# A change to a kernel

A Trainium2 kernel in raw Bass. Each change is traced through the code before it is run; then its result is given, and at the end why.

## The inputs

The reference program's inputs, by name, type and shape:

~~~text
x: float32 [32, 128, 2048]
cond_128: float32 [32, 128]
fside_S_0: float32 [128]
L0_cond_weight: float32 [128, 32, 9]
L0_cond_c_weight: float32 [128, 128]
L1_cond_W0: float32 [128, 128]
L1_cond_b0: float32 [128]
L1_cond_W1: float32 [128, 128]
L1_cond_b1: float32 [128]
L1_cond_W2: float32 [128, 8]
L1_cond_b2: float32 [8]
L1_cond_weight: float32 [8, 128, 128, 1]
L1_cond_bias_k: float32 [8, 128]
L2_cond_W0: float32 [128, 128]
L2_cond_b0: float32 [128]
L2_cond_W1: float32 [128, 128]
L2_cond_b1: float32 [128]
L2_cond_W2: float32 [128, 8]
L2_cond_b2: float32 [8]
L2_cond_weight: float32 [8, 128, 128, 1]
L2_cond_bias_k: float32 [8, 128]
L3_cond_weight: float32 [128, 32, 9]
L3_cond_c_weight: float32 [128, 128]
~~~

## The kernel

This version passes the check below. Parts that the changes do not touch are left out, as marked.

~~~python
from contextlib import ExitStack
import concourse.bass as bass
from concourse import mybir
F32 = mybir.dt.float32
F32R = mybir.dt.float32r
ALU = mybir.AluOpType
ACT = mybir.ActivationFunctionType
AX = mybir.AxisListType
N, C, L = 32, 128, 2048
G = 4
GC = C // G
TAPS, PAD = 9, 4
PH = C // GC
S = L // PH
BLK = 64
ROWS = S // BLK
ROW = (ROWS + 2) * BLK
PLAIN = 1
SHIFTS = TAPS + PH - 1
TURNS = 3 * SHIFTS
ORDER = [*range(PH, 2 * PH), *range(PH), *range(2 * PH, SHIFTS)]
WHOLE = [*range(PH, 2 * PH), PH - 1, 2 * PH]
PARTIAL = PH - 1
FIRST_MIXED = 2
FIRST_FULL_Z = 1
FIRST_PAIRED = 3
K = 8
D = 128
DMA = 16
ACT_OUT = 3
RELAY = G * DMA
SQ = 32
RUNS = 4
FINE = 5
ATT = 2 * K
BIAS = 2 * G + 1
MIXED = K + 1
SAMPLES = N // G
PLANED = 2
def conditioned_residual_kernel(nc, x, cond, side, conv0_w, ctx0_w, mix1, mix2, conv3_w, ctx3_w, out):
    ctx = ExitStack()
    with ctx:
        def sb(name, shape, dt=F32):
            return ctx.enter_context(nc.sbuf_tensor(name, shape, dt))
        def sem(name):
            return ctx.enter_context(nc.semaphore(name))
# ... lines 47 to 77 left out
        bias_last = sb("bias_last", [C, 1])
        ident = sb("ident", [C, C])
# ... lines 80 to 88 left out
        columns = [o0[:, 576 + C * l:704 + C * l] for l in range(2)]
# ... lines 90 to 114 left out
        ps = ctx.enter_context(nc.psum_tensor("ps", [C, 8, 512], F32))
# ... lines 116 to 198 left out
        z_full_edged = sem("z_full_edged")
        bias_last_in = sem("bias_last_in")
        before_last_evac = sem("before_last_evac")
        before_last_turned = sem("before_last_turned")
        before_last_out = sem("before_last_out")
        last_stored = sem("last_stored")
        plain_ends = sem("plain_ends")
        far_zeroed = sem("far_zeroed")
        conv3_done = sem("conv3_done")
        out_act = sem("out_act")
        out_dve = sem("out_dve")
        out_relaid = sem("out_relaid")
        out_woven = sem("out_woven")
        last_conv_done = sem("last_conv_done")
        last_evac = [sem(f"last_evac{h}") for h in range(2)]
        last_turned = [sem(f"last_turned{h}") for h in range(2)]
        last_out = [sem(f"last_out{h}") for h in range(2)]
        out_stored = [sem(f"out_stored{i}") for i in range(2)]
        block = ctx.enter_context(nc.Block())
        def wait(eng, s, value):
            if not isinstance(value, int) or value > 0:
                eng.wait_ge(s, value)
        class Step:
            def __init__(self, half, parity):
                self.half, self.parity, self.i = half, parity, 2 * half + parity
            def has(self, d):
                return not isinstance(self.half, int) or 0 <= self.i + d < N
            def at(self, i):
                return isinstance(self.half, int) and self.i == i
            def par(self, d):
                return (self.parity + d) % 2
            def pair(self, d):
                return self.half + (self.parity + d) // 2
        LOOP = (2, (N - 2) // 2)
        ALL = [Step(i // 2, i % 2) for i in range(N + 1)]
        def bank(t, d):
            return G * t.par(d)
        def fine(t, d):
            return t.has(d) and not (isinstance(t.half, int) and t.i + d < FINE)
        def prod_at(t, d):
            if t.at(-d):
                return ps[:, 6:7, 384:512]
            if t.at(1 - d):
                return ps[:, 0:1, 0:C]
            if t.at(2 - d):
                return ps[:, G:G + 1, 0:C]
            return ps[:, bank(t, d - 1):bank(t, d - 1) + G, 0:2 * C if fine(t, d) else C]
        def planes(buf, s):
            return buf[:, PH * s.start:PH * s.stop].rearrange("c (s p) -> c p s", p=PH)
        def half(h):
            return slice(h * S // 2, (h + 1) * S // 2)
        def rows_half(buf, h):
            return buf.rearrange("c p (a b) -> c p a b", a=ROWS)[:, :, :, h * BLK // 2:(h + 1) * BLK // 2]
        def x_half(buf, h):
            return buf[:, h * L // 2:(h + 1) * L // 2].rearrange("c (b a p) -> c p a b", p=PH, a=ROWS)
        def plain(t, d):
            return isinstance(t.half, int) and (t.i + d < PLAIN or t.i + d == N - 1)
        def home(t, d):
            return slice(1, S + 1) if plain(t, d) else slice(BLK, BLK + S)
        def edges(buf, above=slice(0, PH), below=slice(0, PH)):
            v = buf[:, :, :].rearrange("c p (a b) -> c p a b", b=BLK)
            return ((v[:, above, 0, 1:BLK], v[:, above, ROWS, 0:BLK - 1]),
                    (v[:, below, ROWS + 1, 0:BLK - 1], v[:, below, 1, 1:BLK]))
        def mixed(t, d):
            return not isinstance(t.half, int) or t.i + d >= FIRST_MIXED
        def split_buffer(t, d):
            return 1 if t.at(1 - d) else 0
        def paired_x(t, d):
            return not isinstance(t.half, int) or FIRST_PAIRED <= t.i + d < N - 1
        def paired_z(t, d):
            return not isinstance(t.half, int) or FIRST_PAIRED - 1 <= t.i + d < N - 1
        def pair_partitions(m):
            return slice(C // 2 * m, C // 2 * m + C // 2)
        def split_edges(t, d, buf):
            return edges(buf, slice(PH - 1, PH), slice(0, 1)) if mixed(t, d) else edges(buf)
        def full_z(t, d):
            return not isinstance(t.half, int) or FIRST_FULL_Z <= t.i + d < N - 1
        def full_edges(buf):
            return edges(buf, slice(0, PARTIAL), slice(1, PH))
        def x_order(t, d, buf):
            return buf.rearrange("c (s p) -> c p s", p=PH) if plain(t, d) else \
                buf.rearrange("c (b a p) -> c p a b", p=PH, a=ROWS)
        def row_order(t, d, buf):
            return buf if plain(t, d) else buf.rearrange("c p (a b) -> c p a b", a=ROWS)
        z_last = (x_hi[0], x_lo[0])
        def z_home(t, d):
            return z_last if t.at(N - 1 - d) else (z_hi, z_lo)
        PARTS = (slice(0, S // 2), slice(S // 2, S))
        last_mid = x_full[0][:, :, :].rearrange("c p s -> c (p s)")[:, 0:L].rearrange("c (g s) -> c g s", g=G)
        before_last_x, last_x = x_in[0], x_in[1]
        def turned_bank(h):
            return G * h
        def turned(h):
            k = turned_bank(h)
            return ps[:, k:k + PH, 0:PARTS[h].stop - PARTS[h].start].rearrange("c p s -> c s p")
        def in_order(buf, part):
            return buf[:, PH * part.start:PH * part.stop].rearrange("c (s p) -> c s p", p=PH)
        def phase_columns(w, l, p):
            return w[l][:, p:p + TAPS, GC * p:GC * p + GC]
        def rows(r):
            return slice(GC * r, GC * r + GC)
        def first_part(p, h):
            return mix_w[0][rows(p), :, h, :].bitcast(F32), prod[:, h, :].bitcast(F32)
        def spreads(t, d):
            return RELAY * (t.pair(d) + t.par(d))
        @block.sync
        def _(sp):
            def load_x(t, d):
                b = t.i + d
                if isinstance(b, int) and b - 2 < PLANED:
                    wait(sp, x_lo_done, b - 1)
                else:
                    sp.wait_ge(x_planed, b - 1 - PLANED)
                sp.dma_start(x_in[t.par(d)][:, :], x[b]).then_inc(x_loaded[t.par(d)], DMA)
            def relay_out(t, d, phases=range(PH)):
                b = t.i + d
                sp.wait_ge(out_act, ACT_OUT * (b + 1))
                sp.wait_ge(out_dve, (G - ACT_OUT) * (b + 1))
                wait(sp, out_woven, b)
                for p in phases:
                    sp.dma_start(out_planes[:, p, :], out_taps[rows(p), :, :]).then_inc(out_relaid, DMA)
            def pair_taps():
                sp.wait_ge(conv0_done, 2 * G)
                for l in range(1):
                    sp.wait_ge(taps_raw_step[l], 2)
                    for m in range(2):
                        for h in range(2):
                            sp.dma_start(taps_pair[l][m][h:C:2, :, :], taps_raw[l][pair_partitions(m), h:h + 2 * PH, :])\
                              .then_inc(taps_paired[l], DMA)
            def pair_x(t, d):
                b = t.i + d
                sp.wait_ge(x_full_edged, b + 1 - PLANED)
                sp.wait_ge(conv0_done, G * b)
                for m in range(2):
                    sp.dma_start(x_pair[:, m, :], x_full[t.par(d)][pair_partitions(m), 1:3, :]).then_inc(x_paired, DMA)
            def store(t, d):
                b = t.i + d
                sp.wait_ge(out_woven, b + 1)
                sp.dma_start(out[b].rearrange("(g o) x -> o g x", g=G), out_sb[t.par(d)][:, :]).then_inc(out_stored[t.par(d)], DMA)
            def spread_first():
                sp.wait_ge(prod_hi_done, 1)
                for p in range(2):
                    sp.dma_start(*first_part(p, 0)).then_inc(first_hi, DMA)
                sp.wait_ge(prod_lo_done, 1)
                for p in range(2):
                    sp.dma_start(*first_part(p, 1)).then_inc(first_lo, DMA)
            def spread_mix_w(t, d):
                b = t.i + d
                sp.wait_ge(prod_hi_done, b + 1)
                sp.wait_ge(prod_lo_done, b + 1)
                wait(sp, mix_done, PH * (b - 1))
                for p in range(PH):
                    sp.dma_start(mix_w[t.par(d)][rows(p), :, :, :].rearrange("o g h z -> o g (h z)").bitcast(F32),
                                 prod[:, :, :].rearrange("m h z -> m (h z)").bitcast(F32))\
                      .then_inc(mix_w_spread[t.par(d)], DMA)
            def one(t):
                if t.has(-2):
                    relay_out(t, -2)
                if t.has(3):
                    load_x(t, 3)
                if t.at(2):
                    spread_mix_w(t, 0)
                    pair_taps()
                if paired_x(t, 1):
                    pair_x(t, 1)
                if t.has(-2):
                    store(t, -2)
                if t.has(1) and not t.at(1):
                    spread_mix_w(t, 1)
# ... lines 368 to 372 left out
            sp.dma_start(mlp_rows[4:5, :], side.rearrange("(a c) -> a c", a=1)).then_inc(mlp_rows_in, DMA)
            for l, m in enumerate((mix1, mix2)):
                sp.dma_start(mlp_w[l][1], m[2]).then_inc(hidden_w_in[1], DMA)
            for l, w in enumerate((ctx0_w, ctx3_w)):
                sp.dma_start(ctx_in[l], w).then_inc(ctx_w_in[l], DMA)
            sp.dma_start(conv_in[1], conv3_w).then_inc(conv_w_in[1], DMA)
            sp.dma_start(mix2_in, mix2[6].rearrange("k o i -> o k i")).then_inc(mix2_arrived, DMA)
            sp.dma_start(mix1_w[:, :, :], mix1[6].rearrange("k o i -> o k i")).then_inc(mix1_arrived, DMA)
            sp.dma_start(x_in[1][:, :], x[1]).then_inc(x_loaded[1], DMA)
            zero = Step(0, 0)
            spread_first()
            load_x(zero, 2)
            load_x(zero, 3)
            spread_mix_w(zero, 1)
            for t in ALL[1:N]:
                one(t)
            sp.wait_ge(before_last_out, 2)
            sp.dma_start(out[N - 2], before_last_x[:, :]).then_inc(last_stored, DMA)
            for h, part in enumerate(PARTS):
                sp.wait_ge(last_out[h], 1)
                sp.dma_start(out[N - 1, :, PH * part.start:PH * part.stop], last_x[:, PH * part.start:PH * part.stop])\
                  .then_inc(last_stored, DMA)
            sp.wait_ge(out_stored[0], DMA * (N // 2 - 1))
            sp.wait_ge(out_stored[1], DMA * (N // 2 - 1))
            sp.wait_ge(last_stored, 3 * DMA)
        @block.gpsimd
        def _(pool):
            def plane_x(t, d):
                b = t.i + d
                pool.wait_ge(x_loaded[t.par(d)], DMA * (t.pair(d) + t.par(d)))
                pool.wait_ge(x_lo_done, b)
                pool.wait_ge(x_hi_done, b)
                pool.wait_ge(conv0_done, G * (b - 1))
                x = x_full[t.par(d)]
                pool.tensor_copy(row_order(t, d, x[:, :, home(t, d)]), x_order(t, d, x_in[t.par(d)][:, :])).then_inc(x_planed, 1)
                if not plain(t, d):
                    pool.wait_ge(x_planed, b + 1 - PLANED)
                    for o, i in full_edges(x):
                        last = pool.tensor_copy(o, i)
                    last.then_inc(x_full_edged, 1)
            def weave_out(t, d):
                b = t.i + d
                pool.wait_ge(out_relaid, RELAY * (b + 1))
                if b + 3 < N:
                    if fine(t, 1):
                        pool.wait_ge(mats_lo_done, 2 * (b + 3 - FINE + 1))
                    else:
                        pool.wait_ge(mats_step, 2 * K * (b + 4))
                wait(pool, out_stored[t.par(d)], DMA * t.pair(d))
                pool.tensor_copy(x_order(t, d, out_sb[t.par(d)][:, :]), row_order(t, d, out_planes[:, :, :]))\
                    .then_inc(out_woven, 1)
# ... lines 424 to 439 left out
            def one(t):
                if t.has(1):
                    plane_x(t, 1)
                if t.has(-2):
                    weave_out(t, -2)
            pool.memset(y_hi[:, 0, :].bitcast(F32), 0.0).then_inc(zeros_done, 1)
            pool.memset(ident[:, :], 0.0).then_inc(ident_step, 1)
            pool.wait_ge(ident_step, 1)
            pool.affine_select(out=ident[:, :], in_=ident[:, :], compare_op=ALU.not_equal, fill=1.0, base=0,
# ... lines 449 to 462 left out
            def spread_first():
                pool.wait_ge(prod_hi_done, 1)
                pool.dma_start(*first_part(PH - 1, 0)).then_inc(first_hi_pool, DMA)
                pool.wait_ge(prod_lo_done, 1)
                for p in range(2, PH):
                    pool.dma_start(*first_part(p, 1)).then_inc(first_lo_pool, DMA)
            def end_rows(i):
                pool.wait_ge(conv0_done, G * (i + 1))
                if i == N - 2:
                    for buf in (x_hi[0], x_lo[0]):
                        pool.memset(buf[:, :, S + 1:S + 2].bitcast(F32), 0.0).then_inc(plain_ends, 1)
                if i == N - 3:
                    pool.memset(x_full[i % 2][:, :, S + 1:S + 2], 0.0).then_inc(plain_ends, 1)
# ... lines 476 to 481 left out
            def bias_for_last():
                pool.wait_ge(bias_tab_done, 3)
                for g in range(G):
                    pool.dma_start(bias_last[rows(g), :], bias_tab[rows(0), N - 1, G + g:G + g + 1]).then_inc(bias_last_in, DMA)
            def end_row_z():
                pool.wait_ge(mix_done, PH * (N - 1) + 1)
                pool.memset(z_full[:, :, S + 1:S + 2], 0.0).then_inc(plain_ends, 1)
# ... lines 489 to 495 left out
        HALOS = 6
        FAR = 9
        @block.scalar
        def _(act):
            def high_x(t, d):
                b, p = t.i + d, split_buffer(t, d)
                act.wait_ge(x_planed, b + 1 - PLANED)
                act.wait_ge(conv0_done, G * b if b > PLANED else G)
                act.activation(x_hi[p][:, :, home(t, d)], x_full[t.par(d)][:, :, home(t, d)], ACT.Copy).then_inc(x_hi_done, 1)
                if not plain(t, d):
                    act.wait_ge(x_hi_done, b + 1)
                    for o, i in split_edges(t, d, x_hi[p]):
                        last = act.activation(o, i.bitcast(F32), ACT.Copy)
                    last.then_inc(x_hi_edged, 1)
            def edges_low_x(t, d):
                b, p = t.i + d, split_buffer(t, d)
                act.wait_ge(x_lo_done, b + 1)
                for o, i in split_edges(t, d, x_lo[p]):
                    last = act.activation(o, i.bitcast(F32), ACT.Copy)
                last.then_inc(x_lo_edged, 1)
            def edges_z(t):
                for z, done in ((z_hi, z_hi_done), (z_lo, z_lo_done)):
                    if z is z_lo and full_z(t, 0):
                        whole_z(t)
                    act.wait_ge(done, 2 * (t.i + 1))
                    for o, i in (edges(z, slice(PH - 1, PH), slice(0, 1)) if full_z(t, 0) else edges(z)):
                        last = act.activation(o, i.bitcast(F32), ACT.Copy)
                last.then_inc(z_edged, 1)
            def whole_z(t):
                b = t.i
                for h in range(2):
                    act.wait_ge(z_lo_done, 2 * b + h + 1)
                    k = bank(t, 0) + 2 * h
                    act.activation(z_full[:, 2 * h:2 * h + 2, home(t, 0)], ps[:, k:k + 2, :], ACT.Identity,
                                   bias=bias_tab[:, b, 2 * G:BIAS]).then_inc(z_full_done, 1)
                act.wait_ge(z_full_done, 2 * (b + 1 - FIRST_FULL_Z))
                for o, i in full_edges(z_full):
                    last = act.activation(o, i, ACT.Copy)
                last.then_inc(z_full_edged, 1)
            def plane_x1(h):
                act.wait_ge(x_loaded[1], DMA)
                act.activation(rows_half(x_full[1][:, :, BLK:BLK + S], h), x_half(x_in[1], h), ACT.Copy).then_inc(x1_planed, 1)
            def high_x1():
                act.wait_ge(x1_planed, 2)
                act.activation(x_hi[1][:, :, BLK:BLK + S], x_full[1][:, :, BLK:BLK + S], ACT.Copy).then_inc(x_hi_done, 1)
                act.wait_ge(x_hi_done, 2)
                for o, i in edges(x_hi[1]):
                    last = act.activation(o, i.bitcast(F32), ACT.Copy)
                last.then_inc(x_hi_edged, 1)
            def high_y(t):
                b = t.i
                for g in range(G):
                    act.wait_ge(conv0_done, G * b + g + 1)
                    act.activation(y_hi[:, g, :], ps[:, bank(t, 0) + g, :], ACT.Identity,
                                   bias=bias_tab[:, b, g:g + 1]).then_inc(y_hi_done, 1)
            def high_z(t):
                b = t.i
                if t.at(0):
                    act.wait_ge(bias_tab_done, 3)
                for h in range(2):
                    act.wait_ge(mix_done, PH * b + 2 * h + 2)
                    k = bank(t, 0) + 2 * h
                    act.activation(z_home(t, 0)[0][:, 2 * h:2 * h + 2, home(t, 0)], ps[:, k:k + 2, :], ACT.Identity,
                                   bias=bias_tab[:, b, 2 * G:BIAS]).then_inc(z_hi_done, 1)
            def evac_out(t, d):
                b = t.i + d
                wait(act, out_relaid, RELAY * b)
                for g in range(ACT_OUT):
                    act.wait_ge(conv3_done, G * b + g + 1)
                    act.activation(out_taps[:, g, :], ps[:, bank(t, d) + g, :], ACT.Identity,
                                   bias=bias_tab[:, b, G + g:G + g + 1]).then_inc(out_act, 1)
            def taps_high(l, p):
                act.wait_ge(taps_zeroed[l], 4)
                act.wait_ge(taps_raw_step[l], 2)
                act.activation(phase_columns(taps_hi, l, p), taps_raw[l][:, :, :], ACT.Copy)\
                   .then_inc(taps_hi_done[l], 1)
            def spread_first():
                act.wait_ge(prod_hi_done, 1)
                act.dma_start(*first_part(2, 0)).then_inc(first_hi, DMA)
            def gelus(m):
                act.wait_ge(hidden_psum, m + 1)
                act.wait_ge(mlp_cols_done, 1)
                for l in range(2):
                    o, h = hid[l][m], ps[:, 6, 64 + 32 * (2 * m + l):96 + 32 * (2 * m + l)]
                    if m == 1:
                        o = o.rearrange("c (a n) -> c a n", a=G)
                        h = h.rearrange("c (a n) -> c a n", a=1).to_broadcast([C, G, N])
                    act.activation(o, h, ACT.Gelu, bias=mlp_b[l][m]).then_inc(hidden_done, 1)
            def mix2_transposed(h):
                act.wait_ge(mix2T_psum, h + 1)
                act.activation(mix2_wT[:, 4 * h:4 * h + 4, :].rearrange("i k o -> i (k o)"), ps[:, 4 + h, :],
                               ACT.Copy).then_inc(mix2T_done, 1)
            def high_mats(t, d):
                b = t.i + d
                act.wait_ge(prod_done, G * b)
                for n, (hi, mat) in enumerate(((mat1_hi[:, :], mat1), (mat2T_parts[:, 0, :], mat2T))):
                    act.wait_ge(mats_step, 2 * K * b + 2 * (K - 1) + n + 1)
                    act.activation(hi, mat[:, :], ACT.Copy).then_inc(mats_hi_done, 1)
            def one(t):
                if fine(t, 1):
                    high_mats(t, 1)
                if t.has(0):
                    high_y(t)
                if t.has(1):
                    high_x(t, 1)
                if t.at(N - 1):
                    last_z(t)
                    evac_before_last()
                else:
                    evac_out(t, -1)
                    if t.at(1):
                        high_z(t)
                    if not plain(t, 1):
                        edges_low_x(t, 1)
                    if not t.at(1):
                        high_z(t)
                    if not plain(t, 0):
                        edges_z(t)
            def last_z(t):
                b = t.i
                for h in range(2):
                    act.wait_ge(mix_done, PH * b + 2 * h + 2)
                    k = bank(t, 0) + 2 * h
                    act.activation(z_full[:, 2 * h:2 * h + 2, home(t, 0)], ps[:, k:k + 2, :], ACT.Identity,
                                   bias=bias_tab[:, b, 2 * G:BIAS]).then_inc(z_full_done, 1)
                act.wait_ge(z_full_done, 2 * (b + 1 - FIRST_FULL_Z))
                act.activation(z_last[0][:, :, home(t, 0)], z_full[:, :, home(t, 0)], ACT.Copy).then_inc(z_hi_done, 2)
            def evac_before_last():
                act.wait_ge(out_relaid, RELAY * (N - 2))
                for g in range(2, G):
                    act.wait_ge(conv3_done, G * (N - 2) + g + 1)
                    act.activation(out_taps[:, g, :], ps[:, g, :], ACT.Identity,
                                   bias=bias_tab[:, N - 2, G + g:G + g + 1]).then_inc(before_last_evac, 1)
            def before_last_in_order():
                act.wait_ge(before_last_turned, 2)
                act.activation(x_order(ALL[N - 2], 0, before_last_x[:, :])[:, 0:2], row_order(ALL[N - 2], 0, ps[:, 0:2, :]),
                               ACT.Copy).then_inc(before_last_out, 1)
            def evac_last(h):
                act.wait_ge(last_conv_done, 2)
                act.activation(last_mid[:, 0:2, PARTS[h]], ps[:, G:G + 2, PARTS[h]], ACT.Copy).then_inc(last_evac[h], 1)
            def last_in_order(h):
                act.wait_ge(bias_last_in, G * DMA)
                act.wait_ge(last_turned[h], PH)
                act.activation(in_order(last_x, PARTS[h]), turned(h), ACT.Identity, bias=bias_last[:, :]).then_inc(last_out[h], 1)
            def product_out(t, d):
                act.wait_ge(prod_lo_done, t.i + d)
                act.wait_ge(prod_done, G * (t.i + d + 1))
                act.activation(prod_sum[:, :], prod_at(t, d)[:, 0, :], ACT.Copy).then_inc(prod_summed, 1)
            act.dma_start(conv_in[0], conv0_w).then_inc(conv_w_in[0], DMA)
            act.dma_start(cond_in, cond).then_inc(cond_arrived, DMA)
            for l, m in enumerate((mix1, mix2)):
                for n in range(2):
                    act.dma_start(mlp_rows[2 * l + n:2 * l + n + 1, :], m[1 + 2 * n].rearrange("(a c) -> a c", a=1))\
                       .then_inc(mlp_rows_in, DMA)
            act.wait_ge(ident_step, 3)
            act.activation(soft[0:1, 56:57], ones[0:1, 0:1], ACT.Gelu).then_inc(gelu_tables, 1)
            act.wait_ge(fold_done, 1)
            act.activation(columns[0].rearrange("c (p o) -> c p o", p=PH),
                           fold[:, :].rearrange("c (a o) -> c a o", a=1).to_broadcast([C, PH, GC]), ACT.Copy)\
# ... lines 655 to 658 left out
            for r in range(G):
                at = (GC + SAMPLES) * r
                act.activation(own_samples[rows(r), :], ident[rows(r), at:at + SAMPLES], ACT.Copy).then_inc(own_done, 1)
            act.wait_ge(condT_psum, 1)
            act.activation(condT, ps[:, 6, 0:N], ACT.Copy).then_inc(condT_done, 1)
# ... lines 664 to 671 left out
            for l in range(2):
                act.activation(att_exp[:, l, :], ps[:, 6, 192 + K * l:192 + K * l + K], ACT.Exp,
                               bias=att_max[l], accum_out=att_sum[:, l:l + 1]).then_inc(exp_done, 1)
            act.wait_ge(ctxT_psum, 2)
            for l in range(2):
# ... lines 677 to 691 left out
            act.activation(bias_tab[:, 0:N, 2 * G], ps[:, 5, 0:N], ACT.Copy).then_inc(bias_tab_done, 1)
            act.wait_ge(bias_tab_done, 3)
            spread_first()
            high_y(zero)
            for p in range(PH):
                taps_high(1, p)
            edges_low_x(zero, 1)
            high_z(zero)
            product_out(zero, 1)
            for t in ALL[1:N]:
                one(t)
            before_last_in_order()
            evac_last(0)
            evac_last(1)
            last_in_order(0)
        @block.vector
        def _(dve):
            def low_x(t, d):
                b, p = t.i + d, split_buffer(t, d)
                dve.wait_ge(x_hi_done, b + 1)
                dve.tensor_tensor(out=x_lo[p][:, :, home(t, d)], in0=x_full[t.par(d)][:, :, home(t, d)],
                                  in1=x_hi[p][:, :, home(t, d)].bitcast(F32), op=ALU.subtract).then_inc(x_lo_done, 1)
            def low_direct(b, s, p, done=False):
                last = dve.tensor_tensor(out=x_lo[b][:, p, 1 + s.start:1 + s.stop], in0=planes(x_in[b], s)[:, p, :],
                                         in1=x_hi[b][:, p, 1 + s.start:1 + s.stop].bitcast(F32), op=ALU.subtract)
                if done:
                    last.then_inc(x_lo_done, 1)
            def low_y(t):
                b = t.i
                for g in range(G):
                    dve.wait_ge(y_hi_done, G * b + g + 1)
                    dve.scalar_tensor_tensor(out=y_lo[:, g, :], in0=ps[:, bank(t, 0) + g, :],
                                             scalar=bias_tab[:, b, g:g + 1],
                                             in1=y_hi[:, g, :].bitcast(F32), op0=ALU.add, op1=ALU.subtract)\
                       .then_inc(y_lo_done, 1)
            def low_z(t):
                b = t.i
                for h in range(2):
                    dve.wait_ge(z_hi_done, 2 * b + h + 1)
                    k = bank(t, 0) + 2 * h
                    dve.scalar_tensor_tensor(out=z_home(t, 0)[1][:, 2 * h:2 * h + 2, home(t, 0)], in0=ps[:, k:k + 2, :],
                                             scalar=bias_tab[:, b, 2 * G:BIAS],
                                             in1=z_home(t, 0)[0][:, 2 * h:2 * h + 2, home(t, 0)].bitcast(F32),
                                             op0=ALU.add, op1=ALU.subtract).then_inc(z_lo_done, 1)
            def evac_out(t, d):
                b = t.i + d
                wait(dve, out_relaid, RELAY * b)
                for g in range(ACT_OUT, G):
                    dve.wait_ge(conv3_done, G * b + g + 1)
                    dve.tensor_scalar(out_taps[:, g, :], ps[:, bank(t, d) + g, :],
                                      bias_tab[:, b, G + g:G + g + 1], None, ALU.add).then_inc(out_dve, 1)
            def mix_matrices(t, d, steps=range(K)):
                b = t.i + d
                wait(dve, prod_done, G * b)
                for k in steps:
                    if t.at(-d):
                        dve.wait_ge(mix2T_done, 1 + k // 4)
                    for l, (w, mat, acc) in enumerate(((mix1_w, mat1, acc1), (mix2_wT, mat2T, acc2))):
                        src, dst = (acc, mat) if k % 2 else (mat, acc)
                        if k:
                            dve.wait_ge(mats_step, 2 * K * b + 2 * (k - 1) + l + 1)
                        inputs = [w[:, k, :], (src if k else ident)[:, :]]
                        o = dst[:, :]
                        if l == 0 and k == K - 1:
                            inputs = [a.rearrange("m (g o) -> m g o", g=G) for a in inputs]
                            o = o.rearrange("m (o g) -> m g o", g=G)
                        dve.scalar_tensor_tensor(out=o, in0=inputs[0], scalar=att_tab[:, b, K * l + k:K * l + k + 1],
                                                 in1=inputs[1], op0=ALU.mult, op1=ALU.add).then_inc(mats_step, 1)
            def low_mats(t, d):
                b = t.i + d
                for n, (lo, hi, mat) in enumerate(((mat1_lo[:, :], mat1_hi[:, :], mat1),
                                                    (mat2T_parts[:, 1, :], mat2T_parts[:, 0, :], mat2T))):
                    dve.wait_ge(mats_step, 2 * K * b + 2 * (K - 1) + n + 1)
                    dve.wait_ge(mats_hi_done, 2 * (b - FINE) + n + 1)
                    dve.tensor_tensor(out=lo, in0=mat[:, :], in1=hi.bitcast(F32), op=ALU.subtract)\
                       .then_inc(mats_lo_done, 1)
            def split_product(t, d):
# ... lines 769 to 777 left out
                if not t.at(1 - d):
                    dve.tensor_reduce(out=prod_sum[:, :], in_=prod_at(t, d).rearrange("m r (h z) -> m z h r", z=C), axis=AX.XY,
                                      op=ALU.add).then_inc(prod_summed, 1)
                dve.wait_ge(prod_summed, b + 1)
                dve.tensor_copy(prod[:, 0, :], prod_sum[:, :]).then_inc(prod_hi_done, 1)
# ... lines 783 to 786 left out
            def turn_taps(l):
                dve.wait_ge(conv_w_in[l], DMA)
                dve.transpose(taps_raw[l][:, :, :], conv_in[l].rearrange("o c t -> o t c")).then_inc(taps_raw_step[l], 1)
                dve.wait_ge(fold_done, 1)
                dve.wait_ge(taps_raw_step[l], 1)
                dve.tensor_tensor(out=taps_raw[l][:, PAD, :], in0=taps_raw[l][:, PAD, :], in1=fold[:, :], op=ALU.add)\
                   .then_inc(taps_raw_step[l], 1)
            def taps_low(l, p):
                dve.wait_ge(taps_hi_done[l], p + 1)
                dve.tensor_tensor(out=phase_columns(taps_lo, l, p), in0=taps_raw[l][:, :, :],
                                  in1=phase_columns(taps_hi, l, p).bitcast(F32), op=ALU.subtract)\
                   .then_inc(taps_lo_done[l], 1)
            def one(t):
                if t.has(1):
                    mix_matrices(t, 1)
                if fine(t, 1):
                    low_mats(t, 1)
                if t.has(0):
                    low_y(t)
                if t.has(1):
                    split_product(t, 1)
                if t.has(1) and not t.at(2):
                    low_x(t, 1)
                if t.at(N - 1):
                    evac_before_last()
                    last_low_z(t)
                else:
                    evac_out(t, -1)
                    if t.at(2):
                        low_x(t, 1)
                    low_z(t)
            def last_low_z(t):
                dve.wait_ge(z_hi_done, 2 * N)
                dve.tensor_tensor(out=z_last[1][:, :, home(t, 0)], in0=z_full[:, :, home(t, 0)],
                                  in1=z_last[0][:, :, home(t, 0)].bitcast(F32), op=ALU.subtract).then_inc(z_lo_done, 2)
            def evac_before_last():
                dve.wait_ge(out_relaid, RELAY * (N - 2))
                for g in range(2):
                    dve.wait_ge(conv3_done, G * (N - 2) + g + 1)
                    dve.tensor_scalar(out_taps[:, g, :], ps[:, g, :], bias_tab[:, N - 2, G + g:G + g + 1], None, ALU.add)\
                       .then_inc(before_last_evac, 1)
            def before_last_in_order():
                dve.wait_ge(before_last_turned, PH)
                dve.tensor_copy(x_order(ALL[N - 2], 0, before_last_x[:, :])[:, 2:PH], row_order(ALL[N - 2], 0, ps[:, 2:PH, :]))\
                   .then_inc(before_last_out, 1)
            def evac_last(h):
                dve.wait_ge(last_conv_done, G)
                dve.tensor_copy(last_mid[:, 2:G, PARTS[h]], ps[:, G + 2:2 * G, PARTS[h]]).then_inc(last_evac[h], 1)
            def last_in_order(h):
                dve.wait_ge(bias_last_in, G * DMA)
                dve.wait_ge(last_turned[h], PH)
                dve.tensor_scalar(in_order(last_x, PARTS[h]), turned(h), bias_last[:, :], None, ALU.add).then_inc(last_out[h], 1)
            def second(t):
                low_y(t)
                mix_matrices(t, 1)
                evac_out(t, -1)
                low_x(t, 1)
                low_z(t)
                split_product(t, 1)
            def ctx_columns(l):
                dve.scalar_tensor_tensor(
                    out=ctx_cols[l],
                    in0=ps[:, 7, 256 + N * l:256 + N * l + N].rearrange("c (a n) -> c a n", a=1).to_broadcast([C, G, N]),
                    scalar=side_col,
                    in1=of_group[:, :].rearrange("c (g a) -> c g a", a=1).to_broadcast([C, G, N]),
                    op0=ALU.add, op1=ALU.mult).then_inc(ctx_cols_done, 1)
            zero = Step(0, 0)
            dve.wait_ge(ident_step, 2)
            dve.tensor_reduce(out=fold[:, :], in_=ident[:, :].rearrange("c (g o) -> c o g", g=G), axis=AX.X, op=ALU.add)\
               .then_inc(fold_done, 1)
            dve.tensor_reduce(out=of_group[:, :], in_=ident[:, :].rearrange("c (g o) -> c g o", g=G), axis=AX.X,
                              op=ALU.add).then_inc(of_group_done, 1)
            for w in (taps_hi[1], taps_lo[1]):
                dve.memset(w[:, 0:PH - 1, :].bitcast(F32), 0.0).then_inc(taps_zeroed[1], 1)
# ... lines 861 to 875 left out
            for l in range(2):
                dve.tensor_reduce(out=att_max[l], in_=ps[:, 6, 192 + K * l:192 + K * l + K], axis=AX.X, op=ALU.max,
                                  negate=True).then_inc(max_done, 1)
            low_direct(0, half(0), slice(1, 2))
            dve.wait_ge(exp_done, 2)
# ... lines 881 to 915 left out
            low_y(zero)
            low_x(zero, 1)
            mix_matrices(zero, 1, range(3, K))
            low_z(zero)
            dve.wait_ge(taps_zeroed[1], 4)
            for p in range(PH):
                taps_low(1, p)
            split_product(zero, 1)
            second(ALL[1])
            for t in ALL[2:N]:
                one(t)
            before_last_in_order()
            evac_last(0)
            evac_last(1)
            last_in_order(1)
        @block.tensor
        def _(pe):
            def conv_turns(first_bank, l, hi, lo, done, turns, step):
                for n in turns:
                    k, d = n // SHIFTS, ORDER[n % SHIFTS]
                    w, a = ((taps_hi[l], hi), (taps_lo[l], hi), (taps_hi[l], lo))[k]
                    c = step * (d // PH)
                    for g in range(G):
                        tile = pe.matmul(ps[:, first_bank + g, :], w[rows(g), d, :],
                                         a[rows(g), d % PH, c:c + S], start=(n == 0), stop=(n == TURNS - 1))
                        if n == TURNS - 1:
                            tile.then_inc(done, 1)
            def whole_turns(first_bank, l, hi, lo, turns, step, first=False, done=None):
                for k, d in turns:
                    w, a = ((taps_hi[l], hi), (taps_lo[l], hi), (taps_hi[l], lo))[k]
                    c = step * (d // PH)
                    for g in range(G):
                        tile = pe.matmul(ps[:, first_bank + g, :], w[rows(g), d, :], a[rows(g), d % PH, c:c + S],
                                         start=(first and (k, d) == turns[0]), stop=(done is not None and (k, d) == turns[-1]))
                        if done is not None and (k, d) == turns[-1]:
                            tile.then_inc(done, 1)
            def partial_turns(first_bank, l, full, step, first=False, done=None):
                for n in range(PARTIAL):
                    for p in range(PH):
                        for g in range(G):
                            d = n if p <= n else n + TAPS
                            c = step * (d // PH)
                            tile = pe.matmul(ps[rows(p), first_bank + g, :], taps_raw[l][rows(g), d - p, :],
                                             full[rows(g), d % PH, c:c + S], start=(first and n == 0),
                                             stop=(done is not None and n == PARTIAL - 1))
                            if done is not None and n == PARTIAL - 1 and p == PH - 1:
                                tile.then_inc(done, 1)
            def paired_turn(first_bank, l, pair, stop=None):
                for m in range(2):
                    for half_rows in range(2):
                        at = pair_partitions(half_rows)
                        for p, (tap, c) in enumerate(((1, 0), (0, 0), (2 * PH - 1, 2 * BLK), (2 * PH - 2, 2 * BLK))):
                            tile = pe.matmul(ps[rows(p), first_bank + 2 * m + half_rows, :], taps_pair[l][m][at, tap, :],
                                             pair[at, m, c:c + S], start=False, stop=(stop is not None))
                        if stop is not None:
                            tile.then_inc(stop, 1)
            def rest_turn(first_bank, l, full, first=False, done=None):
                for p, d in enumerate((0, TAPS, 2, SHIFTS - 1)):
                    c = BLK * (d // PH)
                    for g in range(G):
                        tile = pe.matmul(ps[rows(p), first_bank + g, :], taps_raw[l][rows(g), d - p, :],
                                         full[rows(g), d % PH, c:c + S], start=first, stop=(done is not None))
                        if done is not None and p == PH - 1:
                            tile.then_inc(done, 1)
            def conv0_mixed(t, middle=None):
                b = t.i
                hi, lo, full = x_hi[0], x_lo[0], x_full[t.par(0)]
# ... lines 983 to 1044 left out
            def conv3(t, d, turns=range(TURNS)):
# ... lines 1046 to 1056 left out
                conv_turns(bank(t, d), 1, z_hi, z_lo, conv3_done, turns, 1 if plain(t, d) else BLK)
            def turn(first_bank, mid, part, done):
                n = part.stop - part.start
                for g in range(G):
                    for p in range(PH):
                        tile = pe.matmul(ps[rows(g), first_bank + p, 0:n], ident[rows(p), rows(p)], mid[rows(p), g, part],
                                         start=True, stop=True)
                        if g == G - 1:
                            tile.then_inc(done, 1)
            def last_sample():
                order = [(k, d) for k in range(2) for d in WHOLE]
                pe.wait_ge(z_full_done, 2 * (N - FIRST_FULL_Z))
                pe.wait_ge(plain_ends, 4)
                partial_turns(G, 1, z_full, 1, first=True)
                pe.wait_ge(before_last_evac, G)
                turn(0, out_taps, slice(0, S), before_last_turned)
                pe.wait_ge(z_hi_done, 2 * N)
                whole_turns(G, 1, *z_last, order, 1)
                pe.wait_ge(z_lo_done, 2 * N)
                whole_turns(G, 1, *z_last, [(2, d) for d in WHOLE], 1, done=last_conv_done)
                for h in range(2):
                    pe.wait_ge(before_last_out, 2)
                    pe.wait_ge(last_evac[h], 2)
                    turn(turned_bank(h), last_mid, PARTS[h], last_turned[h])
            def product(t, d):
                b = t.i + d
                pe.wait_ge(mats_step, 2 * K * (b + 1))
                at = prod_at(t, d)
                if t.at(-d) or t.at(1 - d) or t.at(2 - d):
                    if t.at(1 - d):
                        pe.wait_ge(z_lo_done, 1)
                    if t.at(2 - d):
                        pe.wait_ge(z_full_done, 1)
                    pe.matmul(at[:, 0, :], mat1[:, :], mat2T[:, :], start=True, stop=True).then_inc(prod_done, G)
                elif not fine(t, d):
                    pe.wait_ge(y_lo_done, G * b)
                    for r in range(G):
                        pe.matmul(at[:, r, :], mat1[rows(r), :], mat2T[rows(r), :], start=True, stop=True)\
                          .then_inc(prod_done, 1)
                else:
                    pe.wait_ge(mats_lo_done, 2 * (b - FINE + 1))
                    pe.wait_ge(y_lo_done, G * b)
                    for n, w in enumerate((mat1_hi, mat1_lo)):
                        for r in range(G):
                            part = pe.matmul(at[:, r, :], w[rows(r), :], mat2T_parts[rows(r), :, :].rearrange("m h z -> m (h z)"),
                                             start=(n == 0), stop=(n == 1))
                            if n == 1:
                                part.then_inc(prod_done, 1)
            def mix(t):
                b, w = t.i, mix_w[t.par(0)]
# ... lines 1107 to 1116 left out
                for n, (g, h, a) in enumerate(terms):
# ... lines 1118 to 1120 left out
                    for p in range(PH):
                        tile = pe.matmul(ps[:, bank(t, 0) + p, :], w[rows(p), g, h, :], a[rows(p), g, :],
                                         start=(n == 0), stop=(n == 3 * G - 1))
                        if n == 3 * G - 1:
                            tile.then_inc(mix_done, 1)
            LATER = 6
            def one(t):
                if t.at(2):
                    conv0_mixed(t, lambda: product(t, 0))
                elif t.has(0) and not t.at(1):
                    conv0_mixed(t)
                if t.at(1):
                    conv3(t, -1, range(SHIFTS))
                    pe.wait_ge(taps_lo_done[1], PH)
                    conv3(t, -1, range(SHIFTS, TURNS))
                    mix(t)
                elif t.at(N - 1):
                    conv3_mixed(t, LATER, lambda: mix(t))
                else:
                    conv3_mixed(t, LATER, lambda: product(t, 1))
                    mix(t)
            def mix2_transposes(h):
                pe.wait_ge(mix2_arrived, DMA)
                pe.wait_ge(att_tab_done, 1)
                for k in range(4):
                    last = pe.transpose(ps[:, 4 + h, 128 * k:128 * k + 128], mix2_in[:, 4 * h + k, :], ident[:, :])
                last.then_inc(mix2T_psum, 1)
            def mixed_bias(k):
                if k == 0:
                    pe.wait_ge(mixed_step, 1)
                    pe.wait_ge(mix2T_done, 2)
                    pe.wait_ge(attT_done, 1)
                    pe.wait_ge(bias_k_in, 2 * DMA)
                w, a = (mix2_wT[:, k, :], mixed_terms[:, k, :]) if k < K else (bias_k[:, :], attT_sb[0:ATT, :])
                last = pe.matmul(ps[:, 5, 0:N], w, a, start=(k == 0), stop=(k == MIXED - 1))
                if k == MIXED - 1:
                    last.then_inc(mixed_psum, 1)
            def contexts():
                pe.wait_ge(ctxT_done, 2)
                pe.wait_ge(att_tab_done, 1)
                for l in range(2):
                    last = pe.matmul(ps[:, 7, 256 + N * l:256 + N * l + N], ctxT[l], condT, start=True, stop=True)
                last.then_inc(ctx_psum, 1)
            def conv_biases():
                pe.wait_ge(ctx_cols_done, 2)
                pe.wait_ge(columns_done, 2)
                for l in range(2):
                    last = pe.matmul(ps[:, 7, 128 * l:128 * l + 128], columns[l],
                                     ctx_cols[l].rearrange("c g n -> c (g n)"), start=True, stop=True)
                last.then_inc(bias_psum, 1)
            def hidden(m):
                pe.wait_ge(hidden_w_in[m], 2 * DMA)
                if m == 0:
                    pe.wait_ge(condT_done, 1)
                else:
                    pe.wait_ge(hidden_done, 2)
                for l in range(2):
                    at = 64 + 32 * (2 * m + l)
                    last = pe.matmul(ps[:, 6, at:at + 32], mlp_w[l][m], condT if m == 0 else hid[l][0],
                                     start=True, stop=True)
                last.then_inc(hidden_psum, 1)
            def logits():
                pe.wait_ge(hidden_done, 4)
                pe.wait_ge(key_w_in, 2 * DMA)
                pe.wait_ge(key_zeroed, 1)
                pe.wait_ge(key_b_in, 2 * DMA)
                o = ps[:, 6, 192:192 + ATT]
                pe.matmul(o, ones[0:1, :], key_b, start=True, stop=False)
                for l in range(2):
                    last = pe.matmul(o, hid[l][1], key_pair[:, K * l:K * l + ATT], start=False, stop=(l == 1))
                last.then_inc(logits_psum, 1)
            def spread_attention():
                pe.wait_ge(spread_done, 1)
                pe.wait_ge(ctxT_done, 2)
                for r in range(G):
                    pe.matmul(ps[:, G + r, 384:512], ones[rows(r), :], spread[rows(r), :, :].rearrange("n m k -> n (m k)"),
                              start=True, stop=True).then_inc(att_tab_psum, 1)
            def keep_busy(n, banks=range(G)):
                for i in range(n):
                    pe.matmul(ps[:, banks[i % len(banks)], :], y_hi[:, 0, 0:C], y_hi[:, 0, :], start=True, stop=True)
# ... lines 1201 to 1204 left out
            pe.wait_ge(cond_arrived, DMA)
            pe.transpose(ps[:, 6, 0:N], cond_in, ident[0:N, 0:N]).then_inc(condT_psum, 1)
            keep_busy(3)
            hidden(0)
            pe.wait_ge(mlp_rows_in, 5 * DMA)
            pe.transpose(ps[:, 6, N:N + 5], mlp_rows, ident[0:5, 0:5]).then_inc(mlp_cols_psum, 1)
            keep_busy(1)
            pe.wait_ge(taps_hi_done[0], PH)
# ... lines 1213 to 1228 left out
            pe.wait_ge(bias_k_in, 2 * DMA)
            pe.matmul(ps[:, 6, 320:320 + N], bias_k[0:K, :], attT_sb[0:K, :], start=True, stop=True).then_inc(agg_psum, 1)
            conv0(zero, range(16, 26))
            conv_biases()
# ... lines 1233 to 1254 left out
_INS = ['x', 'cond_128', 'fside_S_0', 'L0_cond_weight', 'L0_cond_c_weight',
# ... lines 1256 to 1258 left out
def kernel(**inputs):
# ... lines 1260 to 1265 left out
    for name in _INS:
# ... lines 1267 to 1270 left out
        a[name] = nc.dram_tensor(f"in_{name}", v.shape, _mybir.dt.from_np(v.dtype), kind="ExternalInput").ap()
    out = nc.dram_tensor("out", (N, C, L), F32, kind="ExternalOutput").ap()
# ... lines 1273 to 1278 left out
~~~

## The check

Each version is built for the chip and then run in the instruction-level simulator with its race detector on. The run must end, and the outputs must be finite and agree with the reference within bounds. A version can fail by a data race, a semaphore race, a deadlock, NaN or inf, wrong values, a read of memory that it has not written, or a refusal by the build. The simulator fills memory that was never written with NaN and refuses most reads of bytes that still belong to an earlier tile.

## Change 1, to the kernel above

~~~diff
--- before.py
+++ after.py
@@ -211,8 +211,8 @@
         out_woven = sem("out_woven")
         last_conv_done = sem("last_conv_done")
         last_evac = [sem(f"last_evac{h}") for h in range(2)]
-        last_turned = [sem(f"last_turned{h}") for h in range(2)]
-        last_out = [sem(f"last_out{h}") for h in range(2)]
+        last_turned = [sem(f"last_turned{q}") for q in range(PH)]
+        last_out = [sem(f"last_out{q}") for q in range(PH)]
         out_stored = [sem(f"out_stored{i}") for i in range(2)]
         block = ctx.enter_context(nc.Block())
         def wait(eng, s, value):
@@ -284,13 +284,11 @@
         def z_home(t, d):
             return z_last if t.at(N - 1 - d) else (z_hi, z_lo)
         PARTS = (slice(0, S // 2), slice(S // 2, S))
+        QUARTERS = [slice(S // PH * q, S // PH * (q + 1)) for q in range(PH)]
         last_mid = x_full[0][:, :, :].rearrange("c p s -> c (p s)")[:, 0:L].rearrange("c (g s) -> c g s", g=G)
         before_last_x, last_x = x_in[0], x_in[1]
-        def turned_bank(h):
-            return G * h
-        def turned(h):
-            k = turned_bank(h)
-            return ps[:, k:k + PH, 0:PARTS[h].stop - PARTS[h].start].rearrange("c p s -> c s p")
+        def turned(q):
+            return ps[:, q, :].rearrange("c (p s) -> c s p", p=PH)
         def in_order(buf, part):
             return buf[:, PH * part.start:PH * part.stop].rearrange("c (s p) -> c s p", p=PH)
         def phase_columns(w, l, p):
@@ -388,13 +386,13 @@
                 one(t)
             sp.wait_ge(before_last_out, 2)
             sp.dma_start(out[N - 2], before_last_x[:, :]).then_inc(last_stored, DMA)
-            for h, part in enumerate(PARTS):
-                sp.wait_ge(last_out[h], 1)
+            for q, part in enumerate(QUARTERS):
+                sp.wait_ge(last_out[q], 1)
                 sp.dma_start(out[N - 1, :, PH * part.start:PH * part.stop], last_x[:, PH * part.start:PH * part.stop])\
                   .then_inc(last_stored, DMA)
             sp.wait_ge(out_stored[0], DMA * (N // 2 - 1))
             sp.wait_ge(out_stored[1], DMA * (N // 2 - 1))
-            sp.wait_ge(last_stored, 3 * DMA)
+            sp.wait_ge(last_stored, (1 + PH) * DMA)
         @block.gpsimd
         def _(pool):
             def plane_x(t, d):
@@ -633,10 +631,10 @@
             def evac_last(h):
                 act.wait_ge(last_conv_done, 2)
                 act.activation(last_mid[:, 0:2, PARTS[h]], ps[:, G:G + 2, PARTS[h]], ACT.Copy).then_inc(last_evac[h], 1)
-            def last_in_order(h):
+            def last_in_order(q):
                 act.wait_ge(bias_last_in, G * DMA)
-                act.wait_ge(last_turned[h], PH)
-                act.activation(in_order(last_x, PARTS[h]), turned(h), ACT.Identity, bias=bias_last[:, :]).then_inc(last_out[h], 1)
+                act.wait_ge(last_turned[q], PH)
+                act.activation(in_order(last_x, QUARTERS[q]), turned(q), ACT.Identity, bias=bias_last[:, :]).then_inc(last_out[q], 1)
             def product_out(t, d):
                 act.wait_ge(prod_lo_done, t.i + d)
                 act.wait_ge(prod_done, G * (t.i + d + 1))
@@ -704,6 +702,7 @@
             evac_last(0)
             evac_last(1)
             last_in_order(0)
+            last_in_order(2)
         @block.vector
         def _(dve):
             def low_x(t, d):
@@ -832,10 +831,10 @@
             def evac_last(h):
                 dve.wait_ge(last_conv_done, G)
                 dve.tensor_copy(last_mid[:, 2:G, PARTS[h]], ps[:, G + 2:2 * G, PARTS[h]]).then_inc(last_evac[h], 1)
-            def last_in_order(h):
+            def last_in_order(q):
                 dve.wait_ge(bias_last_in, G * DMA)
-                dve.wait_ge(last_turned[h], PH)
-                dve.tensor_scalar(in_order(last_x, PARTS[h]), turned(h), bias_last[:, :], None, ALU.add).then_inc(last_out[h], 1)
+                dve.wait_ge(last_turned[q], PH)
+                dve.tensor_scalar(in_order(last_x, QUARTERS[q]), turned(q), bias_last[:, :], None, ALU.add).then_inc(last_out[q], 1)
             def second(t):
                 low_y(t)
                 mix_matrices(t, 1)
@@ -928,6 +927,7 @@
             evac_last(0)
             evac_last(1)
             last_in_order(1)
+            last_in_order(3)
         @block.tensor
         def _(pe):
             def conv_turns(first_bank, l, hi, lo, done, turns, step):
@@ -1074,10 +1074,16 @@
                 whole_turns(G, 1, *z_last, order, 1)
                 pe.wait_ge(z_lo_done, 2 * N)
                 whole_turns(G, 1, *z_last, [(2, d) for d in WHOLE], 1, done=last_conv_done)
-                for h in range(2):
+                for q, part in enumerate(QUARTERS):
                     pe.wait_ge(before_last_out, 2)
-                    pe.wait_ge(last_evac[h], 2)
-                    turn(turned_bank(h), last_mid, PARTS[h], last_turned[h])
+                    pe.wait_ge(last_evac[q // 2], 2)
+                    n = part.stop - part.start
+                    for g in range(G):
+                        for p in range(PH):
+                            tile = pe.matmul(ps[rows(g), q, n * p:n * p + n], ident[rows(p), rows(p)], last_mid[rows(p), g, part],
+                                             start=True, stop=True)
+                            if g == G - 1:
+                                tile.then_inc(last_turned[q], 1)
             def product(t, d):
                 b = t.i + d
                 pe.wait_ge(mats_step, 2 * K * (b + 1))
~~~

### Trace

1. The diff, hunk by hunk.
   - Semaphores: `last_turned` and `last_out` grow from 2 to `PH` = 4 entries each.
   - Helpers: `QUARTERS` is added and `turned_bank` removed. `turned(q)` now reads the one bank `ps[:, q, :]` as `(p s)`.
   - Sync: four stores of quarters of `last_x`, and a final wait on `last_stored` for `(1 + PH) * DMA`.
   - Scalar: `last_in_order(q)` on `QUARTERS[q]`, called for 0 and 2.
   - Vector: the same, called for 1 and 3.
   - Tensor: the two `turn` calls on `last_mid` become four loops. They write `ps[rows(g), q, n * p:n * p + n]`, read `last_mid[rows(p), g, part]` and increment `last_turned[q]`.

2. Sizes. PH = 128 // 32 = 4 and S = 2048 // 4 = 512, so the quarters are 0:128, 128:256, 256:384 and 384:512. With n = 128, p = 0 writes columns 0:128 and p = 3 writes 384:512. This fills exactly 512 fp32 values, one bank of 2 KiB. The last trip, q = 3, lands in bank 3, and nothing crosses a bank.

3. Shapes of the final copy. `turned(q)` is 128 x 128 x 4 in (c, s, p). `in_order(last_x, QUARTERS[q])` takes columns 512q to 512q + 512 and is also (c, s, p) = 128 x 128 x 4. Element (s, p) of quarter q goes to position 4(128q + s) + p. Output row 32g + o receives `last_mid[32p + o, g, s]` through a 32 x 32 identity. That is the mapping of the old `turn`, with p moved from the bank to a column block, so the values match if every write lands.

4. Are the bytes of `last_mid` ready? q // 2 gives 0, 0, 1, 1. Quarters 0 and 1 lie in `PARTS[0]` = 0:256, quarters 2 and 3 in `PARTS[1]`. `last_evac[h]` gets one increment from ScalarE (g 0:2) and one from VectorE (g 2:4). `pe.wait_ge(last_evac[q // 2], 2)` therefore covers all four g for the quarter that is read.

5. Are banks 0 to 3 free? Before this, `turn(0, out_taps, slice(0, S), before_last_turned)` fills them. ScalarE reads 0:2 and VectorE 2:4, each incrementing `before_last_out` once. `pe.wait_ge(before_last_out, 2)` closes the write-after-read in all four banks. The convolution of the last sample stands in banks 4 to 7, which the new turns no longer touch. The evacuation of half 1 may run beside turns 0 and 1 without sharing a bank with them.

6. Semaphore counts. At g = 3 the four values of p each increment `last_turned[q]`, which totals 4 = PH, the value awaited. Matmuls start and complete in program order according to the TensorE page, so 4 stands for all 16. Each `last_out[q]` has a single writer: ScalarE for 0 and 2, VectorE for 1 and 3. Sync waits for 1 on each.

7. Does the tail end? `last_stored` receives 16 from `out[N - 2]` and 4 x 16 from the quarters, 80 in all, and (1 + 4) * 16 = 80. As this is the full total, the sharing of one semaphore among DMAs is harmless. TensorE waits on nothing that the final copies produce: it depends only on the evacuations, which precede `last_in_order` on both queues. No cycle forms.

8. Engines that write `last_x` at once: ScalarE writes columns 0:512 and 1024:1536, VectorE 512:1024 and 1536:2048. These are disjoint. Both follow `last_turned[q]`, which stands behind the whole convolution of sample N - 1, and hence behind its use of `x_in[1]`. `bias_last_in` is still awaited at 4 * DMA. Both operands are fp32, reads come from PSUM and writes go to SBUF, so they are legal for both engines.

9. Cross-engine banks. While TensorE writes bank 1, ScalarE may read bank 0. While it writes bank 2, VectorE may read bank 1. Each bank is written only once in this phase and is read only after its own semaphore. There is no conflict between engines.

10. Written-bits. Each of the sixteen matmuls has `start=True`. The one for p = 1 clears the bits of bank q in quadrant g, including those over the columns of p = 0. The PSUM page of the Trainium skill says that only bits are cleared and data stay. No later matmul adds to those columns, so no sum is lost.

11. Do two TensorE writes meet in one bank? At q = 0, g = 0 the order is: p = 0 uses stationary and moving partitions 0:32 and writes bank 0, partitions 0:32, columns 0:128. p = 1 uses partitions 32:64 and writes bank 0, partitions 0:32, columns 128:256. p = 2 and p = 3 do the same from partitions 64:96 and 96:128. These are four row tiles of the 32-row mode with one output quadrant and one bank. No wait stands between them; the waits stand outside the g and p loops.

12. Does queue order close this? The PSUM page of the Trainium skill states that different row tiles may not access the same bank at the same time, that software must keep them apart, and that two TensorE writes from different row tiles of one tiling mode into one bank x quadrant raise the collision error. Disjoint columns are no protection, and 128 columns is above the four at which the error was seen. The TensorE page reports matmuls in different row groups starting about 4 ns apart and running together, so completion in order does not prevent overlap.

13. Comparison with the removed form. `turn` writes `first_bank + p`, so row tile p has its own bank. `conv_turns`, `partial_turns` and `rest_turn` pair row tile g with bank g, and `product` pairs r with bank r. The new loop has bank q for every p and loses that separation. It recurs in every g of every quarter; at q = 3, g = 3 the tiles at partitions 0, 32, 64 and 96 all write bank 3, partitions 96:128.

14. Omitted lines. The bodies of `conv3` and `mix` are partly left out, but the new turns wait on `last_conv_done` through `last_evac`, so these do not alter step 11.

15. Weighing. Counts, shapes, readiness of `last_mid`, reuse of banks 0 to 3 and the final stores all close. One fault remains: row tiles of one mode writing the same bank and quadrant with nothing between them, on every schedule. If the race detector counts two accesses of the tensor queue as ordered, the values come out right and the version passes; that is the uncertainty. The forecast is a PSUM bank conflict, met first at q = 0, g = 0, between p = 0 and p = 1.

Verdict before the run: it fails with a data race (chance of passing: 39 in 100).

### Result

The version failed with a data race.

~~~text
PsumBankConflict: PSUM bank conflict (core 0): PE WRITE(ps) and the earlier PE WRITE(ps) both use PSUM bank 0, partitions 0-31, and nothing orders them: the earlier instruction is PE instruction #9137 and engine PE is only synchronized with PE instructions through #9136. PSUM collision: two Tensor Engine matmuls from different row tiles (stationary operands at SBUF partitions 0 and 32, tiling mode 32x32) write the same PSUM bank quadrant (partitions 0-31 and 0-31) without ordering. The PE array runs different row tiles of one tiling mode concurrently; on trn2 this is NRT error 1004 (PSUM_COLLISION) at 4 or more fp32 columns per matmul and silently wrong sums at 1-2 columns.
Prior Instruction I-7299 :  PE Matmult wait:S[last_evac0]>=2 out=[dt.float32@ps_set:[[4096, 32], [1, 128]]] in=[dt.float32@x_full0_set:[[2560, 32], [1, 128]], dt.float32@ident_set:[[128, 32], [1, 32]]] start_tensor_calc=True stop_tensor_calc=True tile_size=(32, 32) tile_position=(0, 0) 
Current Instruction I-7300 :  PE Matmult out=[dt.float32@ps_set+128:[[4096, 32], [1, 128]]] in=[dt.float32@x_full0_set+81920:[[2560, 32], [1, 128]], dt.float32@ident_set+4128:[[128, 32], [1, 32]]] start_tensor_calc=True stop_tensor_calc=True tile_size=(32, 32) tile_position=(32, 0) 
~~~

## Trying a fix

Steps 11 to 13 found this fault. Prior I-7299 is p = 0 at tile_position (0, 0), current I-7300 is p = 1 at (32, 0); both write bank 0, partitions 0-31, at q = 0, g = 0. A repair must order each row tile behind the one before it.

~~~diff
--- before.py
+++ after.py
@@ -1079,6 +1079,7 @@
                     pe.wait_ge(last_evac[q // 2], 2)
                     n = part.stop - part.start
-                    for g in range(G):
-                        for p in range(PH):
+                    for p in range(PH):
+                        wait(pe, last_turned[q], p)
+                        for g in range(G):
                             tile = pe.matmul(ps[rows(g), q, n * p:n * p + n], ident[rows(p), rows(p)], last_mid[rows(p), g, part],
                                              start=True, stop=True)
~~~

With p outermost, the four matmuls between waits share one row tile and write four different quadrants. The last of them raises last_turned[q] to p + 1, and the next row tile waits for that count, so it starts after all earlier writes to the bank. Each quarter still totals PH, and the waits need only TensorE's own earlier work, so no deadlock forms. The next quarter uses another bank. The remaining risk is a fault in the final copies that the first conflict hid. Chance of passing: 90 in 100.

The patched version passed the check.

The run confirms that the three waits per quarter order the row tiles and that the counts and final copies pass; the patched version was not run on a chip. The patch cures the fault and keeps all four quarters. It gives up the overlap of row tiles within a quarter. "A repair must order each row tile behind the one before it" is too strong: a separate bank per row tile, as in `turn`, would also do.

## Why change 1 failed

The deciding rule is in the PSUM page of the Trainium skill: different row tiles of one tiling mode run concurrently and need ordering when they write one bank and quadrant. Before the change, `ps[rows(g), first_bank + p, 0:n]` in `turn` gave each row tile its own bank.

A chip would be harmed too: the page reports error 1004 measured at four or more fp32 columns, and here there are 128. This kernel's chip behaviour is not run.

The trace in hindsight. The race was reached by its real cause. Steps 11, 12 and 13 decided it, and they hold.

Step 7 is false where it says of TensorE "it depends only on the evacuations": the loop also has `pe.wait_ge(before_last_out, 2)`. Both increments come from `before_last_in_order()`, issued ahead of `last_in_order` on ScalarE and VectorE, so the absence of a cycle stands.

The recounted figures hold: 4 x 128 = 512 columns, 16 + 64 = 80, and 4 increments per quarter. The patched version keeps these counts.

The first result settles the doubt left in step 15: the detector does not count two tensor-queue writes from different row tiles of one tiling mode to one bank and quadrant as ordered by the queue. With a wait on `last_turned[q]` between them it accepts the same bank layout. The verdict did not rest on left-out lines.

To carry over. When a change packs the outputs of small matmuls into fewer PSUM banks, list for each bank and 32-partition quadrant the start partitions of the operands that write it. Unordered writes from different row tiles of one tiling mode collide there even at disjoint columns.
